# A change to a kernel

A Trainium2 kernel in raw Bass. Each change is traced through the code before it is run; then its result is given, and at the end why.

## The inputs

The reference program's inputs, by name, type and shape:

~~~text
x: float32 [2, 1024, 2048]
ctx_4096: float32 [2, 2048, 2048]
g_xattn: float32 [1]
g_ffn: float32 [1]
L0_xattn_x1_scale: float32 [1]
L0_xattn_x1_zp: float32 [1]
L0_xattn_x2_scale: float32 [1]
L0_xattn_x2_zp: float32 [1]
L0_ffn_U: float32 [2048, 512]
L0_ffn_S: float32 [512]
L0_ffn_V: float32 [2048, 512]
~~~

## The kernel

This version passes the check below. Parts that the changes do not touch are left out, as marked.

~~~python
import concourse.bass as bass
from concourse import mybir
from contextlib import ExitStack
def gated_block_program(nc, x, ctx_in, params, U_t, S, V, out):
    f32, bf16, f16 = mybir.dt.float32, mybir.dt.bfloat16, mybir.dt.float16
    i32, u8 = mybir.dt.int32, mybir.dt.uint8
    ALU, ACT, AX = mybir.AluOpType, mybir.ActivationFunctionType, mybir.AxisListType
    P = 128
    NB, SEQ, D = x.shape
    RANK = V.shape[1]
    KT = D // P
    RT = RANK // P
    W = 512
    HW = 1024
    NQ = D // W
    TB = SEQ // P
    NT = NB * TB
    CK = 2
    CQ = KT // CK
    CB = NQ * CQ
    R = 4
    G = 3
    NST = 10
    NU8 = 8
# ... lines 25 to 30 left out
    x_rows = x.rearrange("b s d -> (b s) d")
    out_rows = out.rearrange("b s d -> (b s) d")
# ... lines 33 to 36 left out
    with es:
        def sb(name, shape, dt):
            return es.enter_context(nc.sbuf_tensor(name, shape, dt))
        def sem(name):
            return es.enter_context(nc.semaphore(name))
# ... lines 42 to 46 left out
        qn = sb("qn", [P, D], bf16)
# ... lines 48 to 53 left out
        u8r = sb("u8r", [P, NU8, CK * W], u8)
# ... lines 55 to 69 left out
        bank = [es.enter_context(nc.psum_tensor(f"bank{i}", [P, W], f32)) for i in range(8)]
        hs, hT = hbuf[:, 0, :, :], hbuf[:, 1, :, :]
        x_u8 = qn[:, HW:D].bitcast(u8)
        s_all = corr[:, 3 * W:3 * W + RANK]
        v_raw = u_hl[:, :, :, :, :].rearrange("p n r a w -> p (n r) (a w)").bitcast(f32)
        junk = hs.rearrange("p k w -> p (k w)").bitcast(bf16)
        flat2 = lambda a: a.rearrange("p a w -> p (a w)")
        v_room = v_hl[:, :, :, :].rearrange("p k a w -> p k (a w)").bitcast(f32)
        q2_room = q2[:, :, :, :].rearrange("p n k w -> p n (k w)").bitcast(f32)\
            .rearrange("p n (s a w) -> p n s a w", s=4, a=CK)
        stages = [v_room[:, CK * i:CK * i + CK, :] for i in range(8)] + [stage[:, i, :, :] for i in range(2)]
        xT_q = lambda g: xT[:, g, :, :, :].rearrange("p a k w -> p (a k) w").bitcast(bf16)
        q_in = {0: qT[:, 1, :, :], 1: xT_q(0), 2: xT_q(1)}
        qT_of = lambda t: q_in[t] if t < G else qT[:, (t + 1) % 2, :, :]
# ... lines 84 to 89 left out
        (C_R1, C_R2, C_C1, C_C2, C_NC1, C_NC2, _, C_F2, C_TG1, C_TG2, C_AF1, C_AF2, C_A, C_AFF,
         C_SMAX, C_SMIN, C_TV) = [const[:, i:i + 1] for i in range(17)]
        C_R, C_C, C_NC, C_F, C_TG, C_AF = [const[:, i:i + 2] for i in range(0, 12, 2)]
# ... lines 93 to 109 stand in the diff
        small = sem("small")
        ratio_ready = sem("ratio_ready")
        centre_ready = sem("centre_ready")
# ... lines 113 to 118 stand in the diff
        corr_ready = sem("corr_ready")
        ln2_ready = sem("ln2_ready")
        st_done = sem("st_done")
# ... lines 122 to 124 left out
        t_written = sem("t_written")
        t_read = sem("t_read")
        x1_row = sem("x1_row")
        x1_pre = sem("x1_pre")
        s1_done = sem("s1_done")
# ... lines 130 to 139 left out
        y_ready = sem("y_ready")
        sq_done = sem("sq_done")
        norm_sum = sem("norm_sum")
        norm_var = sem("norm_var")
        norm_ready = sem("norm_ready")
        split_hi = sem("split_hi")
        split_lo = sem("split_lo")
# ... lines 147 to 155 stand in the diff
        colsum_bank = lambda b, n: bank[4 * (n % 2) + 3] if b == 0 else bank[n]
        h_bank = lambda u: bank[3 + u % 2]
        y_bank = lambda i: bank[5 + i % 3]
        chunk = lambda c: (c // CB, c % CB // CQ, c % CQ)
        q2_chunk = lambda c: flat2(q2[:, c % CB // CQ, CK * (c % CQ):CK * (c % CQ) + CK, :])
        KORD = [[12, 13, 14, 15, 8, 9, 10, 11], [0, 1, 2, 3, 4, 5, 6, 7]]
        VORD = [k // 2 for g in KORD for k in g[::2]]
        VP = KT // 2
        GROUPS = ((0, 1), (1, NQ + 1))
# ... lines 165 to 176 stand in the diff
        LANDED = {c: 16 * sum(SPOT[i][1] is SPOT[c][1] for i in range(c + 1)) for c in range(2 * CB)}
        NEXT = {SPOT[c][2]: c for c in range(CB, 2 * CB) if SPOT[c][2] is not None}
        block = es.enter_context(nc.Block())
        @block.gpsimd
# ... lines 181 to 187 stand in the diff
                    pool.wait_ge(s1_done, unit(TB * b - 1, n) + 1)
                nc.gpsimd.tensor_scalar(q2_chunk(c), u8r[:, c % NU8, :], C_NC2, 1.0, ALU.add, ALU.mult)\
                    .then_inc(q2_pool, 1)
            def pre_row(t):
                pool.wait_ge(q_u8, part_count(t))
                pool.wait_ge(row_ready, t + 1)
                nc.gpsimd.tensor_scalar(xt(t), xt(t), bvec[:, t % R, 1:2], 1.0, ALU.add, ALU.mult).then_inc(x1_row, 1)
            def pre(t, n):
                pool.wait_ge(x1_row, t + 1)
                pool.wait_ge(corr_ready, NQ * (t // TB) + n + 1)
                nc.gpsimd.tensor_tensor(xq(t, n), xq(t, n), corr[:, n * W:(n + 1) * W], ALU.add).then_inc(x1_pre, 1)
            nc.gpsimd.memset(ident_b[:, :], 0.0).then_inc(setup_ready, 1)
            nc.gpsimd.memset(ones_f[:, :], 1.0).then_inc(setup_ready, 1)
            nc.gpsimd.memset(ones_b[:, :], 1.0).then_inc(setup_ready, 1)
            pool.wait_ge(setup_ready, 3)
# ... lines 203 to 209 stand in the diff
                if n == 0:
                    for t in range(G):
                        pre_row(t)
                for t in range(G):
# ... lines 214 to 216 left out
            for t in range(G, NT):
                if t == TB:
                    for c in range(CB, 2 * CB, 2):
                        op2(c)
                pre_row(t)
                for n in range(NQ):
# ... lines 223 to 236 stand in the diff
            def q_transpose(t):
                sp.wait_ge(qn_ready, part_count(t))
                if t > G:
                    sp.wait_ge(s1_done, S1_END(t - 2 if t > G + 1 else 0))
                sp.dma_start_transpose(qT_of(t), qn[:, :]).then_inc(qT_in, 16)
            def x_transpose(u):
                for g in range(2):
                    sp.wait_ge(xs_hi, 2 * u + g + 1)
                    sp.wait_ge(xs_lo, 2 * u + g + 1)
                    if u >= 1:
                        sp.wait_ge(mm3_half, 2 * (u - 1) + g + 1)
                    else:
                        sp.wait_ge(s1_done, S1_END(G - 1))
                    sp.dma_start_transpose(xT[:, g, :, :, :].rearrange("p a k w -> p (a k) w"),
                                           flat2(xs[:, g, :, :])).then_inc(xT_in[g], 16)
            def h_transpose(u):
                sp.wait_ge(h_hi, u + 1)
                sp.wait_ge(h_lo, u + 1)
                if u == NT - 1:
                    sp.wait_ge(s1_done, S1_END(NT - 2))
# ... lines 257 to 281 stand in the diff
                load_v(VORD[i])
            for c in range(CB - 4, CB):
                load_chunk(c)
            q_transpose(G)
            x_transpose(0)
            x_transpose(1)
# ... lines 288 to 339 stand in the diff
                for h in range(2):
                    if t == 2:
                        pe.wait_ge(t_read, h + 1)
# ... lines 343 to 347 left out
                    mm.then_inc(t_written, 1)
# ... lines 349 to 353 left out
            def colsum(b, n, k0=0, k1=KT):
                if k0 == 0 and b == 0 and n >= 2:
                    pe.wait_ge(corr_ready, n - 1)
                if k0 == 0 and b > 0:
                    if n < NQ - 1:
                        pe.wait_ge(x1_ready, S1_END(TB - 1))
                    else:
                        pe.wait_ge(h_hi, TB - 1)
                        pe.wait_ge(h_lo, TB - 1)
# ... lines 363 to 369 left out
            def s1_part(t, n, k0=0, k1=KT):
                i = unit(t, n)
                if k0 == 0:
                    if t < G:
                        if n == 0:
                            pe.wait_ge(t_read, 2 * t + 2)
                        if n >= 2:
                            pe.wait_ge(x1_ready, unit(t, n - 2) + 1)
                    else:
                        if n == 0:
                            pe.wait_ge(qT_in, 16 * (t - G + 1))
                        if i < NQ * G + 3:
                            pe.wait_ge(x1_ready, unit(i - NQ * G, 2) + 1)
# ... lines 383 to 389 left out
                if k1 == KT:
                    mm.then_inc(s1_done, 1)
            def s1(t):
                for n in range(NQ):
                    s1_part(t, n)
            def mm3(u):
                if u == 0:
                    pe.wait_ge(corr_ready, NQ - 1)
                elif u == 1:
                    pe.wait_ge(x1_ready, unit(0, NQ - 1) + 1)
                    pe.wait_ge(norm_ready, 1)
# ... lines 401 to 405 left out
                for g in range(2):
                    pe.wait_ge(xT_in[g], 16 * (u + 1))
                    for a, k in enumerate(KORD[g]):
                        if u == 0 and a % 2 == 0:
                            pe.wait_ge(split_lo, VORD.index(k // 2) + 1)
# ... lines 411 to 417 left out
            def mm4(u):
                pe.wait_ge(hT_in, 16 * (u + 1))
                for n in range(NQ):
# ... lines 421 to 423 left out
                    elif i == 2:
                        pe.wait_ge(corr_ready, NQ)
                        pe.wait_ge(norm_ready, 2)
                    else:
                        pe.wait_ge(y_ready, i - 2)
                    if u == 0:
                        pe.wait_ge(split_lo, VP + RT * (n + 1))
# ... lines 431 to 437 left out
            def norm_sums(g):
                c0, c1 = 8 * g, 8 * g + 8
                pe.wait_ge(sq_done, c1)
# ... lines 441 to 472 left out
            for n in range(NQ):
                s1_part(G, n)
# ... lines 475 to 482 stand in the diff
            mm4(1)
# ... lines 484 to 493 stand in the diff
            mm4(6)
            for n in range(NQ - 1):
                colsum(1, n)
            mm4(7)
# ... lines 498 to 509 left out
        def _(act):
            def op1(c):
                act.wait_ge(SPOT[c][1], LANDED[c])
                if c >= NU8 and c < CB or c >= CB + NU8:
                    if on_dve(c - NU8):
                        act.wait_ge(q2_dve, dve_count(c - NU8))
                    else:
                        act.wait_ge(q2_pool, pool_count(c - NU8))
                nc.scalar.activation(u8r[:, c % NU8, :], flat2(SPOT[c][0]), ACT.Identity,
                                     bias=P_Z2, scale=C_R2).then_inc(ctx_u8, 1)
# ... lines 520 to 526 stand in the diff
                    op1(CB + i)
                    if CB + i in NEXT:
                        refill(NEXT[CB + i])
            def op2(t):
                if t < G:
                    for h in range(2):
                        act.wait_ge(q_u8, part_count(t, h))
                        if h == 1:
                            act.wait_ge(qn_ready, part_count(t, 0))
                        nc.scalar.activation(qn[:, h * HW:(h + 1) * HW], x_u8[:, h * HW:(h + 1) * HW], ACT.Identity,
                                             bias=C_NC1, accum_out=r1p[:, t % R, h:h + 1]).then_inc(qn_ready, 1)
                else:
                    act.wait_ge(q_u8, part_count(t))
                    if t >= R:
# ... lines 541 to 546 stand in the diff
                    if u > 0:
                        act.wait_ge(xT_in[g], 16 * u)
                    nc.scalar.activation(xs[:, g, 0, :], xhalf(u, g), ACT.Identity, bias=ln2[:, u % 2, 7:8],
                                         scale=ln2[:, u % 2, 5:6]).then_inc(xs_hi, 1)
            def hid_hi(u):
                act.wait_ge(mm3_half, 2 * u + 2)
                if u > 0:
                    act.wait_ge(hT_in, 16 * u)
                else:
                    act.wait_ge(sq_done, 16)
                nc.scalar.activation(hs[:, 0:RT, :].rearrange("p k w -> p (k w)"), h_bank(u)[:, :], ACT.Copy, scale=HS)\
                    .then_inc(h_hi, 1)
            def column_correction(b, n):
                act.wait_ge(colsum_done, NQ * b + n + 1)
                if b > 0:
                    act.wait_ge(x1_pre, unit(TB * b - 1, n) + 1)
                elif n == 0:
# ... lines 564 to 566 left out
                nc.scalar.activation(corr[:, n * W:(n + 1) * W], colsum_bank(b, n)[:, :], ACT.Identity,
                                     bias=C_AFF, scale=C_AF1).then_inc(corr_ready, 1)
            squares = [0]
            def square(i, src):
                if squares[0]:
                    act.wait_ge(sq_done, squares[0])
                squares[0] += 1
                nc.scalar.activation(junk, src, ACT.Square, accum_out=ssq[:, i:i + 1]).then_inc(sq_done, 1)
            def v_square(j):
                act.wait_ge(v_in[j], 16)
                square(j, v_raw[:, 2 * j:2 * j + 2, :].rearrange("p k w -> p (k w)"))
            def u_squares(n):
                act.wait_ge(u_in[n], 16)
                for i in range(2):
                    square(8 + 2 * n + i, u_raws[n][:, i * HW:(i + 1) * HW])
            def v_high(i):
# ... lines 583 to 594 stand in the diff
                else:
                    act.wait_ge(split_lo, 2 * n + 2)
                act.dma_start(u_raw(n), U_r[:, :, n * W:(n + 1) * W]).then_inc(u_in[n], 16)
            def u_high(n):
                act.wait_ge(norm_ready, 2)
                act.wait_ge(split_lo, VP + RT * (0, 0, 2, 2)[n])
                for r in range(RT):
# ... lines 602 to 656 stand in the diff
            hid_hi(2)
            stream(0, 2)
# ... lines 659 to 691 stand in the diff
                if u + 2 < NT:
                    x_hi(u + 2)
                if u + 3 < NT:
# ... lines 695 to 697 left out
        def _(dve):
            ts, stt, tt = nc.vector.tensor_scalar, nc.vector.scalar_tensor_tensor, nc.vector.tensor_tensor
            smalls = [0]
            def step(ins):
                smalls[0] += 1
                ins.then_inc(small, 1)
                dve.wait_ge(small, smalls[0])
            def early(ins):
                smalls[0] += 1
                ins.then_inc(small, 1)
# ... lines 708 to 714 left out
            def ratios():
# ... lines 716 to 721 left out
                ts(C_NC, C_C, -1.0, None, ALU.mult).then_inc(centre_ready, 1)
                dve.wait_ge(centre_ready, 1)
            def constants():
# ... lines 725 to 728 left out
                ts(C_AFF, C_AF1, -float(D), C_F2, ALU.mult, ALU.mult).then_inc(const_ready, 1)
                dve.wait_ge(const_ready, 1)
            def largest_s():
                dve.wait_ge(s_in, 16)
                step(nc.vector.tensor_reduce(C_SMAX, s_all, AX.X, ALU.max))
# ... lines 734 to 748 stand in the diff
                step(nc.vector.bn_aggr(ln1[:, 0:2], st1[:, :, :]))
                early(ts(neg, mean, -1.0, None, ALU.mult))
                inverse_root(var, w, y, a)
                step(ts(scale, y, C_R1, None, ALU.mult))
                step(ts(bias, neg, scale, P_Z1, ALU.mult, ALU.add))
                if 0 < t <= G:
                    dve.wait_ge(t_written, 2 * t)
                elif t > G:
                    dve.wait_ge(qT_in, 16 * (t - G))
                if t < G:
                    for h in range(2):
                        ts(x_u8[:, h * HW:(h + 1) * HW], ring[:, t % R, h * HW:(h + 1) * HW], scale, bias,
                           ALU.mult, ALU.add).then_inc(q_u8, 1)
                else:
                    ts(x_u8, xt(t), scale, bias, ALU.mult, ALU.add).then_inc(q_u8, 1)
            def row_correction(t):
                dve.wait_ge(qn_ready, part_count(t))
                if t >= R:
                    dve.wait_ge(x1_row, t - R + 1)
                if t < G:
                    ins = ts(bvec[:, t % R, 1:2], r1p[:, t % R, 0:1], r1p[:, t % R, 1:2], C_AF2, ALU.add, ALU.mult)
# ... lines 770 to 782 stand in the diff
            def op2_b1(*odd):
                for i in odd:
                    op2(CB + i)
            def x1_unit(t, n):
                i = unit(t, n)
                dve.wait_ge(x1_pre, i + 1)
                dve.wait_ge(s1_done, i + 1)
                stt(xq(t, n), unit_bank(t, n)[:, :], C_A, xq(t, n), ALU.mult, ALU.add).then_inc(x1_ready, 1)
                dve.wait_ge(x1_ready, i + 1)
                nc.vector.bn_stats(st2[:, t % R, n, :], xq(t, n)).then_inc(st2_ready, 1)
            def x1_units(t, ns):
                for n in ns:
                    x1_unit(t, n)
            def stats2(u):
                mean, var, neg, w, y, scale, a, bias = [ln2[:, u % 2, i:i + 1] for i in range(8)]
                dve.wait_ge(st2_ready, S1_END(u))
                if u >= 2:
                    dve.wait_ge(xs_hi, 2 * (u - 1))
                step(nc.vector.bn_aggr(ln2[:, u % 2, 0:2], st2[:, u % R, :, :]))
                early(ts(neg, mean, -1.0, None, ALU.mult))
                inverse_root(var, w, y, a)
                step(ts(scale, y, XS, None, ALU.mult))
                ts(bias, neg, scale, None, ALU.mult).then_inc(ln2_ready, 1)
            def x_lo(u):
                mean, scale = ln2[:, u % 2, 0:1], ln2[:, u % 2, 5:6]
                for g in range(2):
                    if 2 * u + g > 0:
                        dve.wait_ge(xs_lo, 2 * u + g)
                    ts(xn[:, :], xhalf(u, g), mean, scale, ALU.subtract, ALU.mult).then_inc(xn_ready, 1)
                    dve.wait_ge(xn_ready, 2 * u + g + 1)
                    dve.wait_ge(xs_hi, 2 * u + g + 1)
                    tt(xs[:, g, 1, :], xn[:, :], xs[:, g, 0, :], ALU.subtract).then_inc(xs_lo, 1)
            def hid_lo(u):
                dve.wait_ge(h_hi, u + 1)
                flat = lambda a: a.rearrange("p k w -> p (k w)")
                stt(flat(hs[:, RT:2 * RT, :]), h_bank(u)[:, :], HS, flat(hs[:, 0:RT, :]), ALU.mult, ALU.subtract)\
                    .then_inc(h_lo, 1)
            def y_unit(u, n):
                i = NQ * u + n
                dve.wait_ge(y_done, i + 1)
                stt(xq(u, n), y_bank(i)[:, :], cy[:, n:n + 1], xq(u, n), ALU.mult, ALU.add).then_inc(y_ready, 1)
            def y_units(u):
                for n in range(NQ):
                    y_unit(u, n)
            def norm(g):
                w0, w1 = GROUPS[g]
                w = slice(w0, w1)
                total, root, power, scale = [wsc[:, i, w] for i in range(4)]
                dve.wait_ge(norm_sum, g + 1)
                if g == 0:
                    sums, factor = bank[4][:, 0:8], 1.0
                else:
                    sums = bank[7][:, 8:16].rearrange("p (n a) -> p n a", a=2)
                    factor = C_SMAX
# ... lines 837 to 853 stand in the diff
                        ins = ts(us_scale[:, n, :], s_col, wsc[:, 3, 1 + n:2 + n], None, ALU.mult)
                    ins.then_inc(norm_ready, 1)
                dve.wait_ge(norm_ready, g + 1)
            def v_low(i):
                k = slice(2 * VORD[i], 2 * VORD[i] + 2)
                dve.wait_ge(split_hi, i + 1)
                stt(v_hl[:, k, 1, :], v_raw[:, k, :], wsc[:, 3, 0:1], v_hl[:, k, 0, :], ALU.mult, ALU.subtract)\
                    .then_inc(split_lo, 1)
            def u_low(n):
                for r in range(RT):
                    dve.wait_ge(split_hi, VP + RT * n + r + 1)
                    stt(u_hl[:, n, r, 1, :], u_raw(n)[:, r, :], us_scale[:, n, r:r + 1], u_hl[:, n, r, 0, :],
                        ALU.mult, ALU.subtract).then_inc(split_lo, 1)
# ... lines 867 to 892 stand in the diff
                    x1_unit(t, n)
                if n == 1:
                    largest_s()
                    row_correction(3)
            x1_unit(0, NQ - 1)
# ... lines 898 to 930 stand in the diff
            quantise(4)
# ... lines 932 to 995 stand in the diff
                        row_correction(u + 3)
                if u + 1 < NT:
# ... lines 998 to 1004 stand in the diff
    import numpy as _np
# ... lines 1006 to 1025 left out
~~~

## The check

Each version is built for the chip and then run in the instruction-level simulator with its race detector on. The run must end, and the outputs must be finite and agree with the reference within bounds. A version can fail by a data race, a semaphore race, a deadlock, NaN or inf, wrong values, a read of memory that it has not written, or a refusal by the build. The simulator fills memory that was never written with NaN and refuses most reads of bytes that still belong to an earlier tile.

## Change 1, to the kernel above

~~~diff
--- before.py
+++ after.py
@@ -93,17 +93,16 @@
         P_S1, P_S2, P_Z1, P_Z2 = [par[:, i:i + 1] for i in range(4)]
         P_S, P_Z, P_G, s_col = par[:, 0:2], par[:, 2:4], par[:, 4:6], par[:, 6:6 + RT]
         par_in = sem("par_in")
-        x0_in = [sem(f"x0_in{n}") for n in range(NQ)]
-        x_in = [sem(f"x_in{i}") for i in range(R)]
+        x_in = [[sem(f"x_in{i}_{n}") for n in range(NQ)] for i in range(R)]
         s_in = sem("s_in")
         stage_in = [sem(f"stage_in{i}") for i in range(NST)]
-        room_in = [sem(f"room_in{i}") for i in range(8)]
+        room_in = [sem(f"room_in{i}") for i in range(4)]
         v_in = [sem(f"v_in{i}") for i in range(CQ)]
         u_in = [sem(f"u_in{n}") for n in range(NQ)]
         qT_in = sem("qT_in")
         xT_in = [sem(f"xT_in{g}") for g in range(2)]
         hT_in = sem("hT_in")
-        y_stored = [sem(f"y_stored{i}") for i in range(R)]
+        y_stored = [[sem(f"y_stored{i}_{n}") for n in range(NQ)] for i in range(R)]
         setup_ready = sem("setup_ready")
         ident_ready = sem("ident_ready")
         tanh_ready = sem("tanh_ready")
@@ -113,6 +112,7 @@
         const_ready = sem("const_ready")
         smax_ready = sem("smax_ready")
         ctx_u8 = sem("ctx_u8")
+        ctx_u8_dve = sem("ctx_u8_dve")
         q2_pool = sem("q2_pool")
         q2_dve = sem("q2_dve")
         colsum_done = sem("colsum_done")
@@ -147,9 +147,10 @@
         xt = lambda t: ring[:, t % R, :]
         xq = lambda t, n: ring[:, t % R, n * W:(n + 1) * W]
         unit = lambda t, n: G * n + t if t < G else NQ * t + n
-        x_count = lambda t: 16 * (t // R + (0 if t % R == 0 else 1))
         part_count = lambda t, h=1: 2 * t + h + 1 if t < G else 2 * G + t - G + 1
-        on_dve = lambda c: c >= CQ and c % 2 == 1
+        WHOLE = (4, 5, 7)
+        on_dve = lambda c: c in WHOLE or c >= CQ and c % 2 == 1
+        act_u8 = lambda c: c + 1 - sum(i <= c for i in WHOLE)
         dve_count = lambda c: sum(on_dve(i) for i in range(c + 1))
         pool_count = lambda c: c + 1 - dve_count(c)
         unit_bank = lambda t, n: bank[4 * (n % 2) + t] if t < G else bank[(unit(t, n) - NQ * G) % 3]
@@ -165,12 +166,12 @@
         xhalf = lambda t, g: ring[:, t % R, (1 - g) * HW:(2 - g) * HW]
         S1_END = lambda t: unit(t, NQ - 1) + 1
         stage0, stage1 = stages[8:10]
-        room = [q2_room[:, 3 - i // 4, i % 4, :, :] for i in range(8)]
+        room = [q2_room[:, 3, i, :, :] for i in range(4)]
         SPOT, used = {}, {}
         for c in range(CB):
             SPOT[c] = (stages[c % NST], stage_in[c % NST], c - NST)
-        for i, spot in enumerate([8, 9] * 4 + [0, 1, 2, 3, 4, 5, 6, 7] + [8, 9, 0, 1, 2, 3, 8, 9] + [2, 3, 8, 9] * 2):
-            room_spot = spot < 8
+        for i, spot in enumerate([8, 9] * 4 + [0, 1, 2, 3, 8, 9] * 3 + [2, 3, 8, 9, 8, 9]):
+            room_spot = spot < 4
             SPOT[CB + i] = (room[spot] if room_spot else stages[spot],
                             room_in[spot] if room_spot else stage_in[spot], used.get(spot))
             used[spot] = CB + i
@@ -181,7 +182,7 @@
         def _(pool):
             def op2(c):
                 b, n, i = chunk(c)
-                pool.wait_ge(ctx_u8, c + 1)
+                pool.wait_ge(ctx_u8, act_u8(c))
                 if c == 0:
                     pool.wait_ge(centre_ready, 1)
                 if b > 0:
@@ -203,7 +204,8 @@
             nc.gpsimd.affine_select(out=ident_b[:, :], in_=ident_b[:, :], compare_op=ALU.not_equal, fill=1.0,
                                     base=0, pattern=[[-1, P]], channel_multiplier=1).then_inc(ident_ready, 1)
             for c in range(CQ):
-                op2(c)
+                if not on_dve(c):
+                    op2(c)
             for n in range(NQ - 1):
                 for c in range(CQ * (n + 1), CQ * (n + 2), 2):
                     op2(c)
@@ -223,14 +225,16 @@
                     pre(t, n)
         @block.sync
         def _(sp):
-            def load_x(t):
+            def load_x(t, n):
                 if t >= R:
-                    sp.wait_ge(y_stored[t % R], 16 * (t // R))
-                sp.dma_start(xt(t), x_rows[t * P:(t + 1) * P, :]).then_inc(x_in[t % R], 16)
+                    sp.wait_ge(y_stored[t % R][n], 16 * (t // R))
+                sp.dma_start(xq(t, n), x_rows[t * P:(t + 1) * P, n * W:(n + 1) * W]).then_inc(x_in[t % R][n], 16)
             def load_chunk(c):
                 b, n, i = chunk(c)
-                if c >= NST:
-                    sp.wait_ge(ctx_u8, SPOT[c][2] + 1)
+                if c >= NST and c - NST in WHOLE:
+                    sp.wait_ge(ctx_u8_dve, WHOLE.index(c - NST) + 1)
+                elif c >= NST:
+                    sp.wait_ge(ctx_u8, act_u8(c - NST))
                 sp.dma_start(SPOT[c][0], ctx_k[b, :, CK * i:CK * i + CK, n * W:(n + 1) * W]).then_inc(SPOT[c][1], 16)
             def load_v(j):
                 sp.dma_start(v_raw[:, 2 * j:2 * j + 2, :], V_k[:, 2 * j:2 * j + 2, :]).then_inc(v_in[j], 16)
@@ -257,25 +261,34 @@
                 elif u >= 1:
                     sp.wait_ge(y_done, NQ * u)
                 sp.dma_start_transpose(hT_of(u), hs.rearrange("p k w -> p (k w)")).then_inc(hT_in, 16)
-            def store(u):
-                sp.wait_ge(y_ready, NQ * (u + 1))
-                sp.dma_start(out_rows[u * P:(u + 1) * P, :], xt(u)).then_inc(y_stored[u % R], 16)
-            def turn(u):
-                store(u)
-                load_x(u + R)
+            def store(u, n):
+                sp.wait_ge(y_ready, NQ * u + n + 1)
+                sp.dma_start(out_rows[u * P:(u + 1) * P, n * W:(n + 1) * W], xq(u, n)).then_inc(y_stored[u % R][n], 16)
+            def turn(u, h=True):
+                for n in range(NQ):
+                    store(u, n)
+                    if n > 0 and u + R < NT:
+                        load_x(u + R, n - 1)
+                if h:
+                    h_transpose(u + 1)
+                if u + R < NT:
+                    load_x(u + R, NQ - 1)
             sp.dma_start(par[:, :], params).then_inc(par_in, 16)
             for n in (2, 3):
-                sp.dma_start(xq(0, n), x_rows[0:P, n * W:(n + 1) * W]).then_inc(x0_in[n], 16)
+                load_x(0, n)
             load_chunk(0)
-            load_x(1)
+            for n in range(NQ):
+                load_x(1, n)
             load_chunk(1)
             load_chunk(2)
-            load_x(2)
-            for c in range(3, 2 * CQ):
+            for n in range(NQ):
+                load_x(2, n)
+            for c in range(3, 12):
                 load_chunk(c)
-            load_x(3)
+            for n in range(NQ):
+                load_x(3, n)
             sp.dma_start(s_all, S.rearrange("(o a) -> o a", o=1).to_broadcast([P, RANK])).then_inc(s_in, 16)
-            for c in range(2 * CQ, 2 * CQ + 4):
+            for c in range(12, 2 * CQ + 4):
                 load_chunk(c)
             for i in range(CQ):
                 load_chunk(2 * CQ + 4 + i)
@@ -288,52 +301,39 @@
             h_transpose(0)
             x_transpose(2)
             x_transpose(3)
-            h_transpose(1)
             turn(0)
             q_transpose(4)
-            h_transpose(2)
             turn(1)
             q_transpose(5)
+            turn(2)
             x_transpose(4)
-            h_transpose(3)
-            turn(2)
             q_transpose(6)
             x_transpose(5)
-            h_transpose(4)
             turn(3)
             q_transpose(7)
             x_transpose(6)
-            h_transpose(5)
             turn(4)
+            x_transpose(7)
+            turn(5)
             q_transpose(8)
-            x_transpose(7)
-            h_transpose(6)
-            turn(5)
+            turn(6)
             q_transpose(9)
-            h_transpose(7)
-            turn(6)
-            turn(7)
+            turn(7, False)
             q_transpose(10)
             x_transpose(8)
             x_transpose(9)
             h_transpose(8)
-            q_transpose(11)
-            for u in range(TB + 1, NT):
-                if u + 1 < NT:
-                    x_transpose(u + 1)
-                h_transpose(u)
+            for u in range(TB, NT - 2):
                 if u + 3 < NT:
-                    turn(u - 1)
                     q_transpose(u + 3)
-                elif u < NT - 1:
-                    store(u - 1)
-            store(NT - 2)
-            for n in range(NQ):
-                sp.wait_ge(y_ready, NQ * (NT - 1) + n + 1)
-                sp.dma_start(out_rows[(NT - 1) * P:NT * P, n * W:(n + 1) * W], xq(NT - 1, n))\
-                    .then_inc(y_stored[(NT - 1) % R], 16)
+                x_transpose(u + 2)
+                turn(u)
+            h_transpose(NT - 1)
+            turn(NT - 2, False)
+            turn(NT - 1, False)
             for i in range(R):
-                sp.wait_ge(y_stored[i], 16 * (NT // R + (NQ - 1 if i == (NT - 1) % R else 0)))
+                for n in range(NQ):
+                    sp.wait_ge(y_stored[i][n], 16 * (NT // R))
         @block.tensor
         def _(pe):
             def q_pieces(t):
@@ -475,8 +475,8 @@
                 if n == 0:
                     norm_sums(0)
             mm3(0)
+            mm3(1)
             norm_sums(1)
-            mm3(1)
             mm3(2)
             mm4(0)
             mm3(3)
@@ -484,10 +484,12 @@
             s1(4)
             mm4(2)
             s1(5)
-            for u in (3, 4):
-                mm3(u + 1)
-                mm4(u)
-                s1(u + 3)
+            mm3(4)
+            mm4(3)
+            s1(6)
+            mm3(5)
+            s1(7)
+            mm4(4)
             mm3(6)
             mm4(5)
             mm3(7)
@@ -520,7 +522,7 @@
             def refill(c):
                 b, n, i = chunk(c)
                 if SPOT[c][2] is not None:
-                    act.wait_ge(ctx_u8, SPOT[c][2] + 1)
+                    act.wait_ge(ctx_u8, act_u8(SPOT[c][2]))
                 act.dma_start(SPOT[c][0], ctx_k[b, :, CK * i:CK * i + CK, n * W:(n + 1) * W]).then_inc(SPOT[c][1], 16)
             def stream(a, b):
                 for i in range(a, b):
@@ -541,6 +543,10 @@
                         act.wait_ge(row_ready, t - R + 1)
                     nc.scalar.activation(qn[:, :], x_u8, ACT.Identity, bias=C_NC1,
                                          accum_out=r1p[:, t % R, 0:1]).then_inc(qn_ready, 1)
+            def qT_half(t, h):
+                act.wait_ge(t_written, 2 * t + h + 1)
+                nc.scalar.activation(qT_of(t)[:, 8 * h:8 * h + 8, :].rearrange("p k w -> p (k w)"),
+                                     bank[4 + 2 * (t % 2) + h][:, :].bitcast(bf16), ACT.Copy).then_inc(t_read, 1)
             def x_hi(u):
                 act.wait_ge(ln2_ready, u + 1)
                 for g in range(2):
@@ -583,12 +589,13 @@
                 act.wait_ge(norm_ready, 1)
                 k = slice(2 * VORD[i], 2 * VORD[i] + 2)
                 if i == 0:
-                    act.wait_ge(ctx_u8, CB)
+                    act.wait_ge(ctx_u8, act_u8(CB - 1))
+                    act.wait_ge(ctx_u8_dve, len(WHOLE))
                 nc.scalar.activation(v_hl[:, k, 0, :], v_raw[:, k, :], ACT.Copy, scale=wsc[:, 3, 0:1])\
                     .then_inc(split_hi, 1)
             def u_load(n):
                 if n == 2:
-                    act.wait_ge(ctx_u8, CB)
+                    act.wait_ge(ctx_u8, act_u8(CB - 1))
                 elif n == 3:
                     act.wait_ge(q2_pool, pool_count(CB - 1))
                     act.wait_ge(q2_dve, dve_count(CB - 1))
@@ -602,55 +609,61 @@
                     nc.scalar.activation(u_hl[:, n, r, 0, :], u_raw(n)[:, r, :], ACT.Copy, scale=us_scale[:, n, r:r + 1])\
                         .then_inc(split_hi, 1)
             for n in (0, 1):
-                act.dma_start(xq(0, n), x_rows[0:P, n * W:(n + 1) * W]).then_inc(x0_in[n], 16)
+                act.dma_start(xq(0, n), x_rows[0:P, n * W:(n + 1) * W]).then_inc(x_in[0][n], 16)
             act.wait_ge(par_in, 16)
             nc.scalar.activation(C_TG, P_G, ACT.Tanh).then_inc(tanh_ready, 1)
             act.wait_ge(centre_ready, 1)
             op1(0)
             op2(0)
+            qT_half(0, 0)
+            qT_half(0, 1)
             op1(1)
             op1(2)
             op2(1)
-            for c in range(3, 6):
-                op1(c)
+            qT_half(1, 0)
+            qT_half(1, 1)
+            op1(3)
             op2(2)
-            for c in range(6, 15):
+            qT_half(2, 0)
+            qT_half(2, 1)
+            op1(6)
+            for c in range(8, 14):
                 op1(c)
             column_correction(0, 0)
-            for c in range(15, 23):
+            for c in range(14, 20):
+                op1(c)
+            op2(3)
+            for c in range(20, 23):
                 op1(c)
             column_correction(0, 1)
-            op1(23)
-            op2(3)
-            for c in range(24, 31):
+            for c in range(23, CB):
                 op1(c)
+            v_square(VORD[0])
+            v_square(VORD[1])
             column_correction(0, 2)
-            op1(31)
-            for j in VORD:
+            for j in VORD[2:6]:
                 v_square(j)
             column_correction(0, 3)
+            v_square(VORD[6])
+            v_square(VORD[7])
             u_load(2)
             u_load(3)
             x_hi(0)
-            for i in range(4):
+            for i in range(VP):
                 v_high(i)
-            u_load(0)
-            for i in range(4, VP):
-                v_high(i)
+            x_hi(1)
             u_squares(2)
             u_squares(3)
+            u_load(0)
             u_load(1)
-            x_hi(1)
+            hid_hi(0)
+            x_hi(2)
             u_squares(0)
             u_squares(1)
-            hid_hi(0)
-            u_high(0)
-            x_hi(2)
-            u_high(1)
             hid_hi(1)
-            u_high(2)
+            for n in range(NQ):
+                u_high(n)
             x_hi(3)
-            u_high(3)
             act.wait_ge(split_lo, VP + RT * NQ)
             refill(CB)
             refill(CB + 1)
@@ -659,33 +672,33 @@
             op2(4)
             hid_hi(3)
             stream(2, 4)
+            op2(5)
             x_hi(4)
-            op2(5)
-            stream(4, 6)
+            stream(4, 5)
             x_hi(5)
             op2(6)
             hid_hi(4)
-            stream(6, 7)
+            stream(5, 6)
+            op2(7)
             x_hi(6)
-            op2(7)
             hid_hi(5)
             act.wait_ge(s1_done, S1_END(TB - 1))
-            for i in range(8, 16):
+            for i in range(8, 12):
                 refill(CB + i)
             x_hi(7)
-            stream(7, 10)
+            stream(6, 13)
+            hid_hi(6)
+            stream(13, 20)
             op2(8)
-            stream(10, 12)
-            hid_hi(6)
-            stream(12, 23)
+            stream(20, 22)
             hid_hi(7)
-            stream(23, 28)
+            stream(22, 30)
             op2(9)
-            stream(28, 32)
+            stream(30, 32)
             for n in range(NQ):
                 column_correction(1, n)
+            op2(10)
             x_hi(8)
-            op2(10)
             x_hi(9)
             hid_hi(8)
             for u in range(TB, NT - 1):
@@ -734,15 +747,11 @@
                 step(nc.vector.tensor_reduce(C_SMIN, s_all, AX.X, ALU.min))
                 ts(C_SMAX, C_SMIN, -1.0, C_SMAX, ALU.mult, ALU.max).then_inc(smax_ready, 1)
                 dve.wait_ge(smax_ready, 1)
-            def sums1(t, ns=range(NQ)):
-                if t >= 1 and ns[0] == 0:
-                    dve.wait_ge(x_in[t % R], x_count(t))
-                for n in ns:
-                    if t == 0:
-                        dve.wait_ge(x0_in[n], 16)
+            def sums1(t):
+                for n in range(NQ):
+                    dve.wait_ge(x_in[t % R][n], 16 * (t // R + 1))
                     ins = nc.vector.bn_stats(st1[:, n, :], xq(t, n))
-                if ns[-1] == NQ - 1:
-                    ins.then_inc(st_done, 1)
+                ins.then_inc(st_done, 1)
             def quantise(t):
                 mean, var, neg, w, y, a, scale, bias = [ln1[:, i:i + 1] for i in range(8)]
                 dve.wait_ge(st_done, t + 1)
@@ -770,13 +779,14 @@
                 else:
                     ins = ts(bvec[:, t % R, 1:2], r1p[:, t % R, 0:1], C_AF2, None, ALU.mult)
                 ins.then_inc(row_ready, 1)
-            def qT_half(t, h):
-                dve.wait_ge(t_written, 2 * t + h + 1)
-                nc.vector.tensor_copy(qT_of(t)[:, 8 * h:8 * h + 8, :].rearrange("p k w -> p (k w)"),
-                                      bank[4 + 2 * (t % 2) + h][:, :].bitcast(bf16)).then_inc(t_read, 1)
             def op2(c):
                 b, n, i = chunk(c)
-                dve.wait_ge(ctx_u8, c + 1)
+                if c in WHOLE:
+                    dve.wait_ge(SPOT[c][1], LANDED[c])
+                    ts(u8r[:, c % NU8, :], flat2(SPOT[c][0]), C_R2, P_Z2, ALU.mult, ALU.add).then_inc(ctx_u8_dve, 1)
+                    dve.wait_ge(ctx_u8_dve, WHOLE.index(c) + 1)
+                else:
+                    dve.wait_ge(ctx_u8, act_u8(c))
                 if b > 0:
                     dve.wait_ge(s1_done, unit(TB * b - 1, n) + 1)
                 ts(q2_chunk(c), u8r[:, c % NU8, :], C_NC2, None, ALU.add).then_inc(q2_dve, 1)
@@ -837,17 +847,25 @@
                 step(nc.vector.tensor_reduce(total, sums, AX.X, ALU.add))
                 step(ts(root.bitcast(i32), total.bitcast(i32), -0.5, ROOT_GUESS, ALU.mult, ALU.add))
                 for _ in range(2):
-                    step(tt(power, root, root, ALU.mult))
-                    step(stt(power, power, -0.5, total, ALU.mult, ALU.mult))
-                    step(stt(root, power, 1.5, root, ALU.add, ALU.mult))
-                step(tt(root, root, total, ALU.mult))
+                    if g == 0:
+                        step(ts(power, root, root, total, ALU.mult, ALU.mult))
+                        step(ts(power, power, -0.5, 1.5, ALU.mult, ALU.add))
+                        step(ts(root, root, power, None, ALU.mult))
+                    else:
+                        step(tt(power, root, root, ALU.mult))
+                        step(stt(power, power, -0.5, total, ALU.mult, ALU.mult))
+                        step(stt(root, power, 1.5, root, ALU.add, ALU.mult))
+                if g == 0:
+                    step(ts(root, root, total, None, ALU.mult))
+                else:
+                    step(tt(root, root, total, ALU.mult))
                 step(ts(root, root, factor, 1e-30, ALU.mult, ALU.max))
                 step(ts(power.bitcast(i32), root.bitcast(i32), 0x7F800000, None, ALU.bitwise_and))
                 step(nc.vector.reciprocal(scale, power))
                 step(ts(scale, scale, WS, None, ALU.mult))
                 if g == 0:
                     step(ts(C_TV, power, 1.0 / (XS * HS * WS * WS), None, ALU.mult))
-                    tt(C_TV, C_TV, C_TG2, ALU.mult).then_inc(norm_ready, 1)
+                    ts(C_TV, C_TV, C_TG2, None, ALU.mult).then_inc(norm_ready, 1)
                 else:
                     step(ts(cy[:, :], power, C_TV, None, ALU.mult))
                     for n in range(NQ):
@@ -867,26 +885,21 @@
             ratios()
             sums1(0)
             quantise(0)
-            sums1(1, (0, 1))
-            qT_half(0, 0)
-            qT_half(0, 1)
+            sums1(1)
+            quantise(1)
             constants()
             row_correction(0)
-            sums1(1, (2, 3))
-            quantise(1)
-            sums1(2, (0, 1))
-            qT_half(1, 0)
-            qT_half(1, 1)
+            sums1(2)
+            quantise(2)
             row_correction(1)
-            sums1(2, (2, 3))
-            quantise(2)
-            qT_half(2, 0)
-            qT_half(2, 1)
+            op2(4)
+            op2(5)
+            op2(7)
             row_correction(2)
             for n in range(NQ - 1):
                 for c in range(CQ * (n + 1) + 1, CQ * (n + 2), 2):
                     op2(c)
-                if n == 1:
+                if n == 0:
                     sums1(3)
                     quantise(3)
                 for t in range(G):
@@ -898,33 +911,25 @@
             stats2(0)
             norm(0)
             x_lo(0)
-            v_low(0)
-            v_low(1)
             x1_unit(1, NQ - 1)
             x1_unit(2, NQ - 1)
             x1_unit(3, 0)
-            v_low(2)
-            v_low(3)
-            x1_unit(3, 1)
-            v_low(4)
-            v_low(5)
-            x1_unit(3, 2)
-            v_low(6)
-            v_low(7)
-            x1_unit(3, 3)
             stats2(1)
             x_lo(1)
+            for i in range(VP):
+                v_low(i)
+            stats2(2)
             hid_lo(0)
+            x_lo(2)
+            x1_units(3, range(1, NQ))
             norm(1)
             u_low(0)
-            stats2(2)
-            x_lo(2)
             u_low(1)
+            u_low(2)
             hid_lo(1)
-            u_low(2)
+            u_low(3)
             stats2(3)
             x_lo(3)
-            u_low(3)
             y_units(0)
             hid_lo(2)
             sums1(4)
@@ -932,64 +937,86 @@
             y_units(1)
             row_correction(4)
             hid_lo(3)
-            x1_units(4, range(NQ))
+            x1_units(4, (0, 1))
+            sums1(5)
+            x1_unit(4, 2)
+            quantise(5)
+            x1_unit(4, 3)
+            y_unit(2, 0)
             stats2(4)
-            sums1(5)
-            quantise(5)
+            y_unit(2, 1)
+            y_unit(2, 2)
             x_lo(4)
+            y_unit(2, 3)
             row_correction(5)
-            y_units(2)
-            x1_units(5, range(NQ - 1))
-            for u in (3, 4):
-                x1_unit(u + 2, NQ - 1)
-                stats2(u + 2)
-                sums1(u + 3)
-                quantise(u + 3)
-                x_lo(u + 2)
-                row_correction(u + 3)
-                hid_lo(u + 1)
-                y_units(u)
-                x1_units(u + 3, range(NQ - 1))
-            x1_unit(7, NQ - 1)
+            x1_units(5, (0, 1))
+            sums1(6)
+            x1_units(5, (2, 3))
+            stats2(5)
+            quantise(6)
+            x_lo(5)
+            row_correction(6)
+            hid_lo(4)
+            y_units(3)
+            x1_units(6, (0, 1))
+            sums1(7)
+            quantise(7)
+            x1_units(6, (2, 3))
+            stats2(6)
+            x_lo(6)
+            row_correction(7)
+            hid_lo(5)
+            x1_units(7, range(NQ))
             stats2(7)
+            y_unit(4, 0)
+            op2_b1(1)
+            y_unit(4, 1)
             x_lo(7)
-            op2_b1(1, 3)
+            y_unit(4, 2)
+            y_unit(4, 3)
+            op2_b1(3, 5, 7, 9, 11)
+            hid_lo(6)
+            op2_b1(13)
+            y_unit(5, 0)
+            op2_b1(15)
+            y_unit(5, 1)
             sums1(8)
+            y_unit(5, 2)
+            y_unit(5, 3)
             quantise(8)
-            op2_b1(5, 7)
+            op2_b1(17, 19)
+            hid_lo(7)
             row_correction(8)
-            hid_lo(6)
-            for n in range(NQ):
-                op2_b1(9 + 2 * n)
-                y_unit(5, n)
-            op2_b1(17, 19, 21)
-            hid_lo(7)
+            y_unit(6, 0)
+            op2_b1(21)
+            y_unit(6, 1)
             sums1(9)
+            y_unit(6, 2)
+            y_unit(6, 3)
             quantise(9)
-            op2_b1(23, 25)
-            for n in range(NQ - 1):
-                op2_b1(27 + 2 * n)
-                y_unit(6, n)
-            y_unit(6, NQ - 1)
+            op2_b1(23, 25, 27)
             row_correction(9)
+            op2_b1(29, 31)
+            sums1(10)
             y_units(7)
-            x1_units(8, range(NQ))
+            quantise(10)
+            x1_unit(8, 0)
+            row_correction(10)
+            x1_units(8, (1, 2, 3))
             stats2(8)
             x_lo(8)
-            sums1(10)
-            quantise(10)
             x1_units(9, range(NQ))
             stats2(9)
             x_lo(9)
-            row_correction(10)
             hid_lo(8)
-            x1_units(10, range(NQ - 1))
+            x1_units(10, (0, 1))
+            sums1(11)
+            x1_unit(10, 2)
             for u in range(TB, NT):
                 if u + 2 < NT:
-                    x1_unit(u + 2, NQ - 1)
+                    x1_unit(u + 2, 3)
                     stats2(u + 2)
                     if u + 3 < NT:
-                        sums1(u + 3)
                         quantise(u + 3)
                     x_lo(u + 2)
                     if u + 3 < NT:
@@ -998,7 +1025,10 @@
                     hid_lo(u + 1)
                 y_units(u)
                 if u + 3 < NT:
-                    x1_units(u + 3, range(NQ - 1))
+                    x1_units(u + 3, (0, 1))
+                    if u + 4 < NT:
+                        sums1(u + 4)
+                    x1_unit(u + 3, 2)
 _SCALARS = ['L0_xattn_x1_scale', 'L0_xattn_x2_scale', 'L0_xattn_x1_zp', 'L0_xattn_x2_zp', 'g_xattn', 'g_ffn']
 _OUTS = [((2, 1024, 2048), 'float32')]
 def kernel(**inputs):
~~~

### Trace

1. The hunks, in order:
 - Semaphores: `x_in` and `y_stored` become R×NQ lists, `room_in` drops to 4, and `ctx_u8_dve` is new.
 - Helpers: `WHOLE = (4, 5, 7)`, a wider `on_dve`, and `act_u8`.
 - Rooms: `room` has four places, all in `q2_room[:, 3]`, with a new spot list.
 - Pool: waits on `act_u8(c)` and skips WHOLE chunks.
 - Sync: loads and stores go by quarter row, `turn` is rewritten and the order changes.
 - PE: `mm3(1)` precedes `norm_sums(1)`, and later mm3/mm4/s1 calls are reordered.
 - ACT: `refill` waits on `act_u8`, `qT_half` arrives, `v_high`/`u_load` get new counts, and the main sequence is reordered.
 - DVE: `sums1` waits per quarter, `qT_half` leaves, `op2` does WHOLE chunks from the raw stage, `norm` uses pointer scalars for g=0, and the order changes.

2. Sizes: D=2048 gives KT=16, CQ=8, NQ=4, CB=32. RT is 4, since `hs[:, 0:RT, :]` faces a 512-column bank. VP=8, TB=8, NT=16.

3. Do the `act_u8` counts match ACT's increments? ACT runs op1 on 0,1,2,3,6,8,9 and so on. `act_u8(3)`=4, `act_u8(6)`=7-2=5 and `act_u8(8)`=9-3=6, which match positions 4, 5 and 6 of that sequence. The last of batch 0 is `act_u8(31)`=29, and ACT runs 32-3=29. Only DVE increments `ctx_u8_dve`, in the order 4, 5, 7, and `WHOLE.index(c) + 1` gives 1, 2, 3. The counts close.

4. Is a u8r slot reused early? Slots 4, 5 and 7 are first written by DVE itself. op1(12) waits for `dve_count(4)`=1, op1(13) for 2 and op1(15) for 3. DVE runs 4, 5, 7 before 9, so these counts name the right chunks. op1(14) waits for `pool_count(6)`=7-2=5, and pool has then done 0,1,2,3,6. DVE reads back its own u8r result only after `dve.wait_ge(ctx_u8_dve, WHOLE.index(c) + 1)`.

5. Are stages refilled early? Loads of 14, 15 and 17 wait for `ctx_u8_dve` 1, 2 and 3. The load of 16 waits for `act_u8(6)`=5. Each is the read of the previous occupant.

6. Can room fills meet q2 writes? Room s covers 4 k-rows of n=3, so chunks i=24+2s and 25+2s overwrite it. Room 0 is last used at i=20 and room 1 at i=21; room 2 is last used at i=26 and room 3 at i=27. Their first overwriters are i=24, 26, 28 and 30, each waiting for a later op1 count on the same ACT queue. The first fills, i=8..11, follow `act.wait_ge(s1_done, S1_END(TB - 1))`. The list has 8+18+6=32 entries. This closes.

7. Is the moved `qT_half` legal, and does it come in time? ACT reads PSUM as bf16, which the Trainium skill's PSUM page allows at any element-aligned start, and writes SBUF. It waits for `t_written` 2t+h+1. quantise(1) on DVE waits for `t_written` 2, which PE supplies after ACT's op2(0), so no cycle arises there.

8. Does the early part advance? DVE reaches op2(4) after row_correction(1), which needs ACT's op2(1). ACT's op2(2) needs quantise(2), which DVE has already issued. SP's loads 3..9 have no wait, and 10 and 11 wait only for op1(0) and op1(1). op2(3) on ACT follows op1(19); quantise(3) on DVE follows op2(9,11,13,15), all served by op1 up to 15. The early part advances.

9. The ACT middle section now reads, in order: eight `v_square` calls (2, then `VORD[2:6]`, then 2, with `column_correction(0, 2)` and `column_correction(0, 3)` between them), `u_load(2)`, `u_load(3)`, `x_hi(0)`, `v_high(0..7)`, `x_hi(1)`, `u_squares(2)`, `u_squares(3)`, `u_load(0)`, `u_load(1)`, `hid_hi(0)`, `x_hi(2)`, `u_squares(0)`, `u_squares(1)`, `hid_hi(1)`. Can x_hi(1) pass? It needs `ln2_ready` 2. DVE's `stats2(1)` comes before its `v_low` loop and needs only units (1,3) and earlier plus its own predecessors, and the `xT_in` 16 that `x_hi(1)` also waits for comes from `x_transpose(0)`, which SP runs before `h_transpose(0)`, so yes. `u_load(0)` and `u_load(1)` wait for `split_lo` 2 and 4, which DVE gives in `for i in range(VP): v_low(i)` after x_lo(1). That loop needs `split_hi`, already incremented by the `v_high` calls. These pass.

10. Can `hid_hi(0)` pass? Its waits are `act.wait_ge(mm3_half, 2 * u + 2)` and, for u=0, `act.wait_ge(sq_done, 16)`. Each `square` increments `sq_done` by 1. The eight `v_square` calls give 8. Each `u_squares(n)` loops `for i in range(2)`, so n=2 and n=3 give 4. The total ahead of `hid_hi(0)` is 12.

11. Can the missing 4 come from elsewhere? They are the increments of `u_squares(0)` and `u_squares(1)`, which stand after `hid_hi(0)` on the same ACT queue. ACT's queue is strict FIFO by the Trainium skill's PSUM page, so a blocked wait holds everything behind it. Another engine adding to `sq_done` would also upset `act.wait_ge(sq_done, squares[0])`, which counts ACT's own squares exactly. The reference `norm_sums(g)` waits for `c1` = 8 and 16, agreeing that all sixteen squares make 16. Before the change, both `u_squares(0)` and `u_squares(1)` preceded `hid_hi(0)`, so 16 was reached.

12. The wait is therefore never met: ACT waits for `sq_done` 16 with the value at 12. DVE then stops in `hid_lo(0)` at `dve.wait_ge(h_hi, u + 1)`. PE stops in `norm_sums(1)` at `sq_done` 16 after mm3(1), and SP stops in `h_transpose(0)` at `h_hi` 1. No engine can release ACT.

13. Does an earlier fault precede it? In `norm(0)`, the new forms use `[P, 1]` slices (GROUPS[0] is width 1) as pointer scalars, which is legal on VectorE. The per-quarter `x_in` semaphores have one DMA per use: 16 for t<4. `sums1(1)` rewrites st1 after quantise(0), whose `bn_aggr` went through `step`, so st1 has been read. `sums1(5)` and the statistics after it come later than the stall.

14. The stall in step 10 is certain on every schedule, because it lies in one queue's own order. Nothing traced ahead of it fails. The forecast is a deadlock: ACT in `hid_hi(0)` waits for squares that it issues only afterwards.

Verdict before the run: it deadlocks (chance of passing: 2 in 100).

### Result

The version deadlocked.

~~~text
DeadlockException: Deadlock detected!
simulate(): machine quiescent with 8 timeline(s) still parked — deadlock:
  Core 0: ACT waits for an instruction of its own.
  Core 0: ACT is stuck at I-4186 (Activation, kernel.py:563): sq_done (Sem199) is 12 and must be >= 16. ACT I-4194 (Activation, kernel.py:580) would add 1, but comes 5 instructions after this wait, on the same engine; 3 more instructions would add to it.
  Core 0: PE is stuck at I-1474 (EventSemaphore, just before kernel.py:447): sq_done (Sem199) is 12 and must be >= 16. ACT I-4194 (Activation, kernel.py:580) would add 1, but comes 5 instructions after I-4186, where ACT is stuck; 3 more instructions would add to it.
  Core 0: SP is stuck at I-481 (EventSemaphore, just before kernel.py:263): h_hi (Sem195) is 0 and must be >= 1. ACT I-4186 (Activation, kernel.py:563) would add 1, but ACT is stuck at it; 15 more instructions would add to it.
  Core 0: DVE is stuck at I-4952 (TensorScalarPtr, kernel.py:828): h_hi (Sem195) is 0 and must be >= 1. ACT I-4186 (Activation, kernel.py:563) would add 1, but ACT is stuck at it; 15 more instructions would add to it.
  Core 0: PL is stuck at I-155 (EventSemaphore, just before kernel.py:195): q_u8 (Sem180) is 7 and must be >= 8. DVE I-5125 (TensorScalarPtr, kernel.py:772) would add 1, but comes 95 instructions after I-4952, where DVE is stuck; 11 more instructions would add to it.
~~~

## Trying a fix

Step 10 found this fault: `sq_done` at 12 against 16 is its count, and the four additions listed from I-4194 on are those of `u_squares(0)` and `u_squares(1)`. `junk` lies in `hs`, so the wait must stay; moving `hid_hi(0)` below both calls keeps the rest of the new order.

~~~diff
--- before.py
+++ after.py
@@ -657,8 +657,8 @@
             u_load(0)
             u_load(1)
-            hid_hi(0)
             x_hi(2)
             u_squares(0)
             u_squares(1)
+            hid_hi(0)
             hid_hi(1)
             for n in range(NQ):
~~~

All sixteen squares now precede `hid_hi(0)`. `x_hi(2)` needs `stats2(2)`, which DVE runs before `hid_lo(0)`, and `x_transpose(1)`, which SP runs before `h_transpose(0)`, so no new cycle forms. `hid_hi(1)` still waits for `hT_in`. The quarter-row turns and the later streams also close when traced. The risk is a hidden fault there or in a left-out PE line, so passing is likely but not sure. Chance of passing: 77 in 100.

The patched version passed the check.

The patched version passes, so the moved call closes the deadlock and the later order, with the quarter-row turns and streams, ends cleanly in the simulator; it was not run on a chip. The patch cures the fault: the wait on `sq_done` keeps its full count. It gives up the early place of `hid_hi(0)`, whose result now stands behind `x_hi(2)` and four squares.

## Why change 1 failed

The deciding rule is the strict FIFO of ScalarE's queue, from the Trainium skill's PSUM page: a wait cannot be met by increments that stand behind it on its own queue. Before the change, program order supplied the full count, since every square was issued ahead of `hid_hi(0)`. The wait itself guards `hs`, which each square writes through `junk` and `hid_hi(0)` overwrites. A chip would hang too (not run).

The trace in hindsight. The forecast was right, and steps 10 and 11 decided it. The parked engines of step 12 agree with the message, which also shows Pool parked on `q_u8`. The first run reached `hid_hi(0)`, which bears out steps 8 and 9 on the earlier waits. The later room refills of step 6 were not reached in that run; the patched version ran through them and passed. Step 7's supply of `t_written` and step 11's exclusion of other increments rest partly on left-out lines. No second fault appeared once the first was gone.

To carry over. When calls on one in-order engine are reordered, recount for each wait with a fixed total how many of its increments now stand behind it on that same engine. While the wait protects a shared scratch buffer, keep it, and move either the call that waits or the counted uses of the scratch until those uses come first.
